# A change to a kernel

A Trainium2 kernel in raw Bass. Each change is traced through the code before it is run; then its result is given, and at the end why.

## The inputs

From the reference program:

~~~python
kernel_name = 'mk_seq_preln_d2_jaxref_r4_53f6dd'
~~~

The reference program's inputs, by name, type and shape:

~~~text
L0_attn_x: float32 [4, 1024, 256]
L0_attn_ln_w: float32 [256]
L0_attn_ln_b: float32 [256]
L0_attn_Wi: float32 [64, 256]
L0_attn_bi: float32 [64]
L0_attn_Wf: float32 [64, 256]
L0_attn_bf: float32 [64]
L0_attn_Wz: float32 [64, 256]
L0_attn_bz: float32 [64]
L0_attn_Wo: float32 [64, 256]
L0_attn_bo: float32 [64]
L0_attn_Wp: float32 [256, 64]
L0_attn_bp: float32 [256]
L0_ffn_w12: float32 [8, 1024, 256]
L0_ffn_w3: float32 [8, 256, 512]
L0_ffn_gate_w: float32 [8, 256]
L1_attn_Q: float32 [64, 256, 16]
L1_attn_K: float32 [64, 256, 16]
L1_attn_V: float32 [64, 256, 16]
L1_attn_W: float32 [256, 64, 16]
L1_ffn_gate_w: bfloat16 [32, 256]
L1_ffn_bias: float32 [32]
L1_ffn_W1: bfloat16 [32, 256, 128]
L1_ffn_W3: bfloat16 [32, 256, 128]
L1_ffn_W2: bfloat16 [32, 128, 256]
L1_ffn_sw1: bfloat16 [128, 256]
L1_ffn_sw3: bfloat16 [128, 256]
L1_ffn_sw2: bfloat16 [256, 128]
~~~

## The kernel

This version passes the check below. Parts that the changes do not touch are left out, as marked.

~~~python
from contextlib import ExitStack
import concourse.bass as bass
from concourse import mybir
F32 = mybir.dt.float32
F32R = mybir.dt.float32r
BF16 = mybir.dt.bfloat16
I32 = mybir.dt.int32
U32 = mybir.dt.uint32
ALU = mybir.AluOpType
ACT = mybir.ActivationFunctionType
AX_X = mybir.AxisListType.X
P = 128
# ... lines 13 to 29 left out
        at = self.base + self.n
        self.eng.wait_ge(self.sem, at if self.i is None else self.i * self.per + at)
def network(nc, x_in, a_params, w12T, w3T, gate0T, wqkT, wvT, woT, swT, bias1, ewT, out):
    B, S, D = x_in.shape
    T = B * S
    NT = T // P
    KD = D // P
# ... lines 37 to 39 left out
    NH, DQ = wqkT.shape[2], wqkT.shape[3] // 2
    N = (a_params.shape[1] - 3 * D - 4 - 2 * KD) // (4 * KD)
    E1, I1 = bias1.shape[0], ewT.shape[1]
    K1 = 4
    C1 = 2 * (2 * 512) * K1 // E1
    G = 4
# ... lines 46 to 52 left out
    NPAIR = NH // 2
    QT = S // P
    NC2 = S // 512
    ATT_SCALE = (DQ / D) / DQ
    Z_SCALE = (DQ / D) ** 0.5 * (D / DQ) ** 0.5 / NH
# ... lines 58 to 69 left out
    with ExitStack() as ctx:
# ... lines 71 to 95 left out
        at = [arena_at]
        arena_end = arena_at + 4 * arena_size
        def place(name, shape, dt=F32):
            n = 2 if dt == BF16 else 4
            for s in shape[1:]:
                n *= s
            t = nc.alloc_sbuf_tensor_at(name, shape, dt, offset=at[0])
            at[0] += (n + 31) // 32 * 32
            assert at[0] <= arena_end, (name, at[0] - arena_end)
            return t
# ... lines 106 to 108 left out
        at[0] = x_at
        b_w12h = [place("b_w12h0", [P, E0 * 2 * H0], F32R)]
        assert at[0] <= arena_at
        at[0] = arena_at
        PS = ctx.enter_context(nc.psum_tensor("PS", [P, 8, 512], F32))
        b_w12T = place("b_w12T", [P, KD, E0 * 2 * H0])
        at[0] = arena_at
# ... lines 116 to 118 left out
        at[0] = after_weights - 4 * KH * E0 * D
# ... lines 120 to 124 left out
        at[0] = after_weights
# ... lines 126 to 149 left out
        RBUF = 4
        BY = 4
        SCAT0 = 16 * NT * K0 // RBUF
        at[0] = after_weights
        b_w12h.append(place("b_w12h1", [P, E0 * 2 * H0], F32R))
        at[0] = tiles_at = max(after_scan, at[0])
# ... lines 156 to 164 left out
        at[0] = tiles_at
# ... lines 166 to 168 left out
        at[0] = max(at[0], after_tiles)
# ... lines 170 to 186 left out
        b_nti = place("b_nti", [P, E0], I32)
        b_nt = place("b_nt", [P, E0])
        b_end = place("b_end", [P, E0])
        b_zrow = place("b_zrow", [P, E0])
        b_zrowi = place("b_zrowi", [P, E0], I32)
        b_te = place("b_te", [P, TILES0])
        b_ts = place("b_ts", [P, TILES0])
        b_tt = place("b_tt", [P, TILES0])
        b_tei = place("b_tei", [P, TILES0], I32)
# ... lines 196 to 208 stand in the diff
        TURNS = len(TURN_BANK)
        Y_BANK = 6
        at[0] = arena_at
        c_wo = [place(f"c_wo_{n}", [P, D]) for n in range(2)]
        c_xT = [place(f"c_xT{n}", [P, KD, S], F32R) for n in ("_hi", "_lo")]
        c_st = [[place(f"c_st{n}_{h}", [P, KD, P], F32R) for n in ("_hi", "_lo")] for h in range(2)]
        c_stf = [nc.alloc_sbuf_tensor_at(f"c_stf{h}", [P, KD, P], F32, offset=at[0] - 4 * KD * P * (3 - 2 * h)) for h in range(2)]
        c_maskq = place("c_maskq", [P, 512], BF16)
        c_maskk = place("c_maskk", [P, P], BF16)
        c_pick = place("c_pick", [P, NC2, 32])
        c_mr = place("c_mr", [QT, P], F32R)
        heads_at = at[0]
        c_q1 = [place(f"c_q1_{h}", [P, S], F32R) for h in range(2)]
        c_k1 = [place(f"c_k1_{h}", [P, S], F32R) for h in range(2)]
        c_q2 = [place(f"c_q2_{h}", [P, S], F32R) for h in range(2)]
        c_k2 = [place(f"c_k2_{h}", [P, S], F32R) for h in range(2)]
        c_v = place("c_v", [P, QT, NH * DQ])
        c_vh = [place(f"c_vh_{h}", [P, QT, DQ]) for h in range(2)]
        c_p = place("c_p", [P, P_SIZE])
        c_den = [[place(f"c_den_{h}", [P, 512]) for h in range(2)], [place("c_den_late", [P, 512])] * 2]
        c_max = place("c_max", [P, QT])
# ... lines 230 to 249 stand in the diff
        r_th = place("r_th", [P, G, E1])
        r_sc = place("r_sc", [P, G, E1])
        r_sel = place("r_sel", [P, G, E1])
# ... lines 253 to 258 stand in the diff
        r_sum = place("r_sum", [P, E1], BF16)
        r_gsum = place("r_gsum", [P, E1])
        r_tmp = place("r_tmp", [P, G, K1, E1])
        r_wd = place("r_wd", [P, G, E1])
        r_ws = place("r_ws", [P, G, 1])
        r_pos = place("r_pos", [P, G, K1])
        r_skip = place("r_skip", [P, G, K1])
        r_slot = [place(f"r_slot{n}", [P, G, K1], U32) for n in range(2)]
        assert at[0] <= top_at, at[0] - top_at
        at[0] = arena_at
        EBUF = 8
        YBUF = 4
        d_sth = [place(f"d_sth{j}", [I1, GT]) for j in range(2)]
        d_sh = [place(f"d_sh{j}", [I1, GT]) for j in range(2)]
# ... lines 273 to 275 left out
        here, at[0] = at[0], top_at
        d_wb = place("d_wb", [P, EBUF, 3 * D], BF16)
        d_eth = place("d_eth", [I1, 2, C1])
        at[0] = here
        d_wf = place("d_wf", [P, EBUF, 3 * D], F32R)
        d_xeT = [place(f"d_xeT{n}", [P, 2, KD, C1], F32R) for n in ("_hi", "_lo")]
        d_eh = place("d_eh", [I1, 2, C1])
        d_ehs = [place(f"d_eh{n}", [I1, 2, C1], F32R) for n in ("_hi", "_lo")]
# ... lines 284 to 286 left out
        at[0] = acc_at
        d_xT = [place(f"d_xT{g}", [P, KD, GT]) for g in range(NG)]
        assert at[0] <= r_at, at[0] - r_at
        at[0] = arena_at
# ... lines 291 to 299 left out
        s_pass = sem("wait_passed")
# ... lines 301 to 331 left out
        s_scat = [sem(f"rows_scattered{n}") for n in range(RBUF)]
# ... lines 333 to 359 left out
        s_cqk = sem("c_qk_ready")
        s_cqs = sem("c_qk_hi_ready")
# ... lines 362 to 371 left out
        s_cP = sem("c_probs_ready")
        s_cPu = sem("c_probs_multiplied")
        s_cPa = sem("c_probs_added")
# ... lines 375 to 468 left out
        def batch_order(route, nxt):
            heads = []
            for hd in range(NH):
                follows, more, zs = nxt or hd < NH - 1, nxt or hd < NH - 2, hd >= 2
                fetch = nxt and hd == NH - 2
                order = ["M4", "M5", "M6"] * follows + ["X0", "X1", "D"] * fetch + ["M7"] * follows
                order += ["Z2", "Z3"] * (zs and hd % 2 == 1) + ["M8"] * follows + ["D"] * (hd > 0 and not fetch)
                order += ["M9", "M10", "M11"] * follows + ["X2", "X3"] * fetch + ["T"] * follows
                order += ["N0", "N1", "N2", "N3"] * more + ["Z0", "Z1"] * (zs and hd % 2 == 0)
# ... lines 478 to 507 left out
        def splits(b, hd=0):
            return isinstance(b, int) and b == 0 and hd < NH
# ... lines 510 to 525 left out
        def _(sp):
# ... lines 527 to 539 left out
            sp.sem_inc(s_pass, 1)
# ... lines 541 to 555 left out
            sp.sem_inc(s_pass, 1)
# ... lines 557 to 559 left out
            for n in range(RBUF):
                sp.wait_ge(s_scat[n], SCAT0)
# ... lines 562 to 588 left out
            def stage_v(head, h):
                sp.dma_start(c_vh[h][:, :, :], c_v[:, :, bass.ds(head * DQ, DQ)]).then_inc(s_cvh[h], 16)
            def stage_max(H, h, use):
                sp.wait_ge(s_turn[use[0]], use[1] + 1)
                sp.dma_start(c_q2[h][DQ:DQ + 1, :].rearrange("a (t q) -> a t q", t=QT).bitcast(F32),
                             c_mr[:, :].bitcast(F32)).then_inc(s_cm, 16)
            def stage_wo(hp, n):
                sp.dma_start(c_wo[n][:, :], woT[:, bass.ds(hp, 1), :].rearrange("p a d -> p (a d)")).then_inc(s_cwo, 16)
            def spread_inverses(H, h, table):
                r, turn = table["D"]
                sp.wait_ge(s_turn[r], turn + 1)
                for c in range(NC2):
# ... lines 601 to 603 left out
                sp.dma_start(c_rrow[h * DQ:(h + 1) * DQ, :], rden[h:h + 1, :].broadcast_to([DQ, S])).then_inc(s_crl, 16)
            def store_xT(g, table):
                for name in ("U0", "U1"):
                    r, turn = table[name]
                    sp.wait_ge(s_turn[r], turn + 1)
                    sp.sem_inc(s_pass, 1)
                sp.dma_start(xT_d[bass.ds(g, 1), :, :, :].rearrange("a p k t -> (a p) k t"), r_xT[:, :, :]).then_inc(s_dxs, 16)
            def head_operands(b, hp, h, nxt, route, tables):
                hd = hp * 2 + h
# ... lines 613 to 619 stand in the diff
                        if splits(b):
                            sp.wait_ge(s_cws, 32 * min(hd + 2, NH))
                        stage_weights((hd + 3) % NH, 1 - h, not splits(b, hd + 3))
                        if splits(b, hd + 2):
                            store_weights(hd + 2, h)
                if hd:
                    spread_inverses(H - 1, 1 - h, tables[hd])
                if route and hd - 1 in ROUTE_AT:
                    store_xT(b * 2 + (ROUTE_AT.index(hd - 1) - 2), tables[hd - 1])
                if nxt or hd + 1 < NH:
                    stage_max(H + 1, 1 - h, tables[hd]["T"])
                if h == 1 and (nxt or hd + 1 < NH):
                    sp.wait_ge(s_cz, (b * NPAIR + hp) * (QT // 2) + QT)
                    stage_wo((hp + 1) % NPAIR, 1 - hp % 2)
            def batch_operands(b, route, nxt):
# ... lines 635 to 638 left out
                sp.sem_inc(s_pass, 1)
                for hp in range(NPAIR):
                    for h in range(2):
                        head_operands(b, hp, h, nxt, route, tables)
# ... lines 643 to 650 left out
            sp.dma_start(r_swb[:, :], swT).then_inc(s_dl, 16)
# ... lines 652 to 654 left out
            sp.wait_ge(s_cqk, NC2)
# ... lines 656 to 677 left out
            for n in range(2):
                sp.wait_ge(s_scat[n], SCAT0 + 16 * NT * K1 // 2)
# ... lines 680 to 693 left out
        def _(pool):
# ... lines 695 to 729 left out
            for g in range(NG):
                n = g % RBUF
                pool.wait_ge(s_bslot, g + 1)
                for q in range(G):
                    for k in range(K0):
                        pool.indirect_dma_start(
                            routed0, bass.IndirectOffsetOnAxis(ap=b_slot[n][:, q, k:k + 1], axis=0),
                            b_rows[n][:, q, :], None).then_inc(s_scat[n], 16)
                if g:
                    pool.wait_ge(s_scat[(g - 1) % RBUF], (g - 1) // RBUF * (16 * G * K0) + 16 * G * K0)
# ... lines 740 to 743 left out
            pool.sem_inc(s_pass, 1)
            def add_rows(n, r):
                if not (isinstance(n, int) and n == 0):
# ... lines 747 to 749 left out
                pool.sem_inc(s_pass, 1)
# ... lines 751 to 764 left out
            for c in range(NC2):
                st.done(pool.memset(c_pick[:, c, :].rearrange("p (n s) -> p n s", s=NC2)[:, :, c], 1.0))
# ... lines 767 to 772 left out
            def copy_k(H, h):
                pool.wait_ge(s_cqs, H * 6 + 6)
                pool.sem_inc(s_pass, 1)
                pool.tensor_copy(c_k2[h][0:DQ, :], c_k1[h][0:DQ, :].bitcast(F32)).then_inc(s_ck2, 1)
            def scatter_rows(g, n, at):
                for j in at:
                    pool.indirect_dma_start(
                        routed1, bass.IndirectOffsetOnAxis(ap=r_slot[n][:, j // K1, j % K1:j % K1 + 1], axis=0),
                        r_rows[n][:, j // K1, :], None, bounds_check=E1 * C1 - 1, oob_is_err=False).then_inc(s_scat[n], 16)
            def head_adds(b, hd, nxt, route):
                h = hd % 2
                H = b * NH + hd
# ... lines 785 to 791 stand in the diff
                        continue
                    pool.wait_ge(s_cP, H * len(BLOCKS) + (m + 1 + STB))
                    if j == 0:
                        pool.wait_ge(s_cD, H + 1)
                        pool.sem_inc(s_pass, 1)
                        pool.tensor_copy(den[:, :], p).then_inc(s_cPa, 1)
# ... lines 798 to 804 stand in the diff
                        pool.tensor_tensor(den[:, off:], den[:, off:], p, ALU.add).then_inc(s_cPa, 1)
                    if route and m % 3 == 2:
                        for n, a in enumerate(ROUTE_AT):
                            k = (hd - a - 6) * 4 + m // 3
                            if 0 <= k < G * K1:
                                if k == 0:
                                    pool.wait_ge(s_dslot, b * 2 + (n - 1))
                                    pool.sem_inc(s_pass, 1)
                                scatter_rows(b * 2 + (n - 2), n, [k])
# ... lines 814 to 817 left out
            for dst, cols in ((r_gwT[:, :, :].rearrange("p k e -> p (k e)"), slice(0, KD * E1)),
                              (r_s1T[:, :, :, :].rearrange("p k a i -> p (k a i)"), slice(KD * E1, KD * E1 + KD * 2 * I1)),
                              (r_s2T[:, :], slice(KD * E1 + KD * 2 * I1, KD * E1 + KD * 2 * I1 + D))):
                pool.tensor_copy(dst, r_swb[:, cols]).then_inc(s_dcast, 1)
# ... lines 822 to 827 left out
            for n in range(2):
                pool.wait_ge(s_dslot, NG - 1 + n)
                scatter_rows(NG - 2 + n, n, range(G * K1))
            def add_rows(e, half, q):
                j = q % 2
                if not (isinstance(half, int) and half == 0):
                    pool.wait_ge(s_dyst[j], half * 32)
                for a in range(C1 // P):
                    pool.wait_ge(s_dye, e * 2 + (a + 5))
                    pool.sem_inc(s_pass, 1)
# ... lines 838 to 846 left out
        def _(act):
# ... lines 848 to 884 left out
            def scan_exps(p, n):
                act.wait_ge(s_ascan, p * 3 + (n + 1))
                m = (a_fs, a_is, a_c[p])[n]
                act.activation(m[:, :], m[:, :], (ACT.Exp, ACT.Exp, ACT.Tanh)[n]).then_inc(s_aexp, 1)
# ... lines 889 to 892 left out
            def router_exp(g):
                act.wait_ge(s_bgap, g + 1)
                act.activation(b_ex[:, :], b_gap[:, :], ACT.Exp).then_inc(s_bex, 1)
# ... lines 896 to 955 left out
            def take_y(n, r):
                act.wait_ge(s_by, n + 1)
                act.wait_ge(s_btk, n + 3)
                if not (isinstance(n, int) and n < BY):
                    act.wait_ge(s_bst, n * 16 - 16 * (BY - 1))
                act.sem_inc(s_pass, 1)
                act.activation(b_y[:, r, :], PS[:, 6 + r % 2, 0:D], ACT.Identity, bias=zeros[:, 0:1],
                               scale=b_wt[:, r:r + 1]).then_inc(s_bye, 1)
            def tile_step(n, r):
                tanh_half(n, r % 2)
                take_hidden(n - 1, 1 - r % 2)
                if not (isinstance(n, int) and n == TILES0 - 1):
                    take_rows(n + 1, 1 - r % 2)
                take_y(n - 1, (r - 1) % BY)
# ... lines 970 to 984 left out
            take_y(TILES0 - 1, (TILES0 - 1) % BY)
            finish_stage(act, 1)
            for m in c_q2 + c_k2:
                st.done(act.activation(m[DQ:P, :], zeros[DQ:P, 0:1].broadcast_to([P - DQ, S]), ACT.Copy))
# ... lines 989 to 992 left out
                act.wait_ge(s_cw[h], nth * 16 + 16)
                act.activation(c_st[h][0][:, :, :], c_stf[h][:, :, :], ACT.Copy).then_inc(s_wh, 1)
            def high_v(a):
                act.wait_ge(s_gwv, 32)
                cols = slice(a * 512, (a + 1) * 512)
                act.activation(c_wv[0][:, :, cols], c_wvf[:, :, cols], ACT.Copy).then_inc(s_wh, 1)
            def make_xn(batch, g):
                act.wait_ge(s_stat, g + 4 if isinstance(batch, int) and batch == 0 else 6)
# ... lines 1001 to 1006 stand in the diff
                                   scale=rstds[:, bass.ds(t, 1)]).then_inc(s_cxn, 1)
            def rows_of(b, g, n):
                act.wait_ge(s_stat, b + 6)
                if not (isinstance(g, int) and g < 2):
                    act.wait_ge(s_scat[n], g * (8 * G * K1) + (SCAT0 - 8 * n * G * K1))
                act.sem_inc(s_pass, 1)
                for q in range(G):
                    t = g * G + q
                    act.activation(r_rows[n][:, q, 0:D], tile_of(t, 0), ACT.Identity, bias=shifts[:, bass.ds(t, 1)],
                                   scale=rstds[:, bass.ds(t, 1)]).then_inc(s_dxn, 1)
            def last_rows(n):
                act.wait_ge(s_stat, B + (6 + n))
                act.wait_ge(s_scat[n], (NG - 2 + n) * (8 * G * K1) + (SCAT0 - 8 * n * G * K1))
                act.sem_inc(s_pass, 1)
# ... lines 1021 to 1024 left out
            def take_xT(batch, g, table):
                for k in range(KD):
                    act.wait_ge(s_ctp, batch * (KD * S // GT) + (g * KD + k + 1))
                    act.activation(c_xT[0][:, k, g * GT:(g + 1) * GT], PS[:, TURN_BANK[table[f"X{g * KD + k}"][0]], :], ACT.Copy).then_inc(s_cxh, 1)
            def take_v(batch, a, table):
                for t in range(QT):
                    r = table[f"V{a * QT + t}"][0]
                    act.wait_ge(s_cv, batch * (2 * QT) + (a * QT + t + 1))
                    act.activation(c_v[:, t, a * 512:(a + 1) * 512], PS[:, TURN_BANK[r], :], ACT.Copy).then_inc(s_turn[r], 1)
                for n in range(QT - TURNS, QT):
                    r, turn = table[f"V{a * QT + n}"]
                    act.wait_ge(s_turn[r], turn + 1)
                act.sem_inc(s_cve, 1)
            def take_max(H, table):
                act.wait_ge(s_cmT, H + 1)
                if not (isinstance(H, int) and H == 0):
                    act.wait_ge(s_cm, H * 16)
# ... lines 1042 to 1048 stand in the diff
                    dst = yT[h * DQ:(h + 1) * DQ, c * 512:(c + 1) * 512].rearrange("p (t a q) -> p t a q", a=2, q=DQ)[:, :, a, :]
                    act.activation(dst, PS[a * DQ:(a + 1) * DQ, Y_BANK, c * 256:(c + 1) * 256].rearrange("p (t q) -> p t q", q=DQ),
                                   ACT.Copy).then_inc(s_cyn, 1)
            def split_hi(H, h, c, part):
                cols = slice(c * 512, (c + 1) * 512)
                act.wait_ge(s_cqk, H * NC2 + (c + 1))
                dst, src = ((c_q1[h][DQ:P, cols], PS[0:DQ, 0, :]), (c_q1[h][0:DQ, cols], PS[0:DQ, 0, :]),
                            (c_k1[h][0:DQ, cols], PS[DQ:P, 0, :]))[part]
                act.activation(dst, src, ACT.Copy).then_inc(s_cqs, 1)
# ... lines 1058 to 1066 stand in the diff
                    act.wait_ge(s_dxs, g * 16)
                for k in range(KD):
                    act.wait_ge(s_dtp, g * KD + (k + 1))
                    r = table[f"U{k}"][0]
                    act.activation(r_xT[:, k, :], PS[:, TURN_BANK[r], :], ACT.Copy).then_inc(s_turn[r], 1)
            def take_logits(g, table):
                act.wait_ge(s_dsc, g + 1)
                r = table["U2"][0]
                act.activation(r_th[:, :, :].rearrange("p g e -> p (g e)"), PS[:, TURN_BANK[r], 0:G * E1], ACT.Tanh, scale=0.5).then_inc(s_turn[r], 1)
            def head_exps(b, hp, h, nxt, route, tables):
                hd = hp * 2 + h
                pair = b * NPAIR + hp
                H = b * NH + hd
                fetch = nxt and hd == NH - 2
                follows, more = nxt or hd + 1 < NH, nxt or hd + 2 < NH
                table = tables[hd]
                def splits_hi(c, *parts):
                    for part in parts * more:
                        split_hi(H + 2, h, c, part)
                probabilities(H, h, 3)
                if hd:
                    take_y(H - 1, pair + (h - 1), 1 - h, 1, c_yT[hp % 2 if h else 1 - hp % 2])
                for m in (4, 5):
                    probabilities(H, h, m)
                if fetch:
                    take_xT(b + 1, 0, table)
# ... lines 1093 to 1114 stand in the diff
                        probabilities(H + 1, 1 - h, m)
                if splits(b, hd + 3):
                    high_qk(H + 3, pair + (1 + h), 1 - h)
                if nxt and NH - 4 <= hd < NH - 2:
                    make_xn(b + 1, hd - (NH - 4))
                if route:
                    for n, a in enumerate(ROUTE_AT):
                        if hd == a:
                            take_rows_xT(b * 2 + (n - 2), table)
                        if hd == a + 1:
                            take_logits(b * 2 + (n - 2), table)
            def batch_exps(b, route, nxt):
                tables = batch_turns(b)
                for hp in range(NPAIR):
                    for h in range(2):
                        head_exps(b, hp, h, nxt, route, tables)
                take_y(b * NH + (NH - 1), b * NPAIR + (NPAIR - 1), 1, 1, c_yT[1])
# ... lines 1132 to 1163 left out
            take_max(0, first_turns())
            take_first_v(14, 15)
            for m in range(STB):
# ... lines 1167 to 1205 left out
            def take_y(e, half, q, reused=True):
                act.wait_ge(s_dey, e + (EBUF + 1))
                act.wait_ge(s_dgt, e * 2 + (2 * EBUF + 2))
                if reused:
                    act.wait_ge(s_dyst[q % 2], half * 32 - 32)
                act.sem_inc(s_pass, 1)
                for a in range(C1 // P):
                    act.activation(d_y[:, q % YBUF, a, :], PS[:, 4 + q % 2, a * D:(a + 1) * D], ACT.Identity,
                                   bias=zeros[:, 0:1], scale=d_gate[:, q, a:a + 1]).then_inc(s_dye, 1)
# ... lines 1215 to 1227 left out
            for e in range(2, E1):
# ... lines 1229 to 1233 left out
                take_y(e - 2, (e - 2) // 2, (e - 2) % EBUF, e - 2 >= YBUF)
# ... lines 1235 to 1237 left out
            for e in range(E1 - 2, E1):
                take_y(e, e // 2, e % EBUF)
# ... lines 1240 to 1243 left out
        def _(dve):
# ... lines 1245 to 1448 left out
            def tile_step(n, r):
# ... lines 1450 to 1456 left out
                if not (isinstance(n, int) and n == TILES0 - 1):
                    low_rows(n + 1, 1 - j)
                if not (isinstance(n, int) and n < BY):
                    dve.wait_ge(s_bst, n * 16 - 16 * (BY - 1))
                    dve.sem_inc(s_pass, 1)
# ... lines 1462 to 1515 left out
            def low_xT(batch, g, table):
                for k in range(KD):
                    r = table[f"X{g * KD + k}"][0]
                    dve.wait_ge(s_cxh, batch * (KD * S // GT) + (g * KD + k + 1))
                    dve.tensor_tensor(c_xT[1][:, k, g * GT:(g + 1) * GT], PS[:, TURN_BANK[r], :],
                                      c_xT[0][:, k, g * GT:(g + 1) * GT].bitcast(F32), ALU.subtract).then_inc(s_turn[r], 1)
            def split_lo(H, h, c, k):
                cols = slice(c * 512, (c + 1) * 512)
                dst, rows, hi = ((c_q2[h][0:DQ, cols], slice(0, DQ), c_q1[h]), (c_k1[h][DQ:P, cols], slice(DQ, P), c_k1[h]))[k]
                dve.wait_ge(s_cqs, H * 6 + (c * 3 + k + 2))
                dve.tensor_tensor(dst, PS[rows, 0, :], hi[0:DQ, cols].bitcast(F32), ALU.subtract).then_inc(s_cks, 1)
# ... lines 1527 to 1534 left out
            def maximum(H, n, table, name):
# ... lines 1536 to 1546 left out
                dve.sem_inc(s_pass, 1)
# ... lines 1548 to 1552 left out
            def normalise_y(pair, yT):
                dve.wait_ge(s_cyn, pair * (4 * NC2) + 6 * NC2)
                dve.wait_ge(s_crl, pair * 32 + 32)
                dve.sem_inc(s_pass, 1)
                dve.tensor_tensor(yT[:, :], yT[:, :], c_rrow[:, :], ALU.mult).then_inc(s_cym, 1)
            def normalise_first(pair, yT):
                dve.wait_ge(s_cyn, pair * (4 * NC2) + 4 * NC2)
                dve.wait_ge(s_crl, pair * 32 + 16)
                dve.sem_inc(s_pass, 1)
                dve.tensor_tensor(yT[0:DQ, :], yT[0:DQ, :], c_rrow[0:DQ, :], ALU.mult)
            def normalise_last(H, pair, yT):
                dve.wait_ge(s_cyn, pair * (4 * NC2) + 6 * NC2)
                for c in range(NC2):
                    cols = slice(c * 512, (c + 1) * 512)
                    dve.wait_ge(s_cD, H + (3 + c + 1))
                    dve.tensor_tensor(yT[DQ:P, cols], yT[DQ:P, cols], PS[DQ:P, 4 + c, :], ALU.mult).then_inc(s_cym, 1)
            def add_z(b, pair, units, table):
                for n in units:
                    r = table[f"Z{n}"][0]
                    dve.wait_ge(s_cz, pair * (QT // 2) + (n + 1 + QT))
# ... lines 1573 to 1584 left out
            def choose_experts():
# ... lines 1586 to 1590 left out
                st.done(dve.tensor_copy(idx, r_ix[:, :, 0:K1]))
            def mark_experts():
                st.sync()
                st.done(dve.tensor_tensor(r_oh[:, :, :, :].rearrange("p g k e -> p (g k) e"),
                                          iota[:, 0:E1].rearrange("p (a e) -> p a e", a=1).broadcast_to([P, G * K1, E1]),
                                          r_idx[:, :, :].broadcast_to([P, G * K1, E1]), ALU.is_equal))
# ... lines 1597 to 1603 left out
            def prefixes(g, bank, turn):
                dve.wait_ge(s_dpre, g + 1)
                pre = PS[:, bank, 0:G * E1].rearrange("p (g e) -> p g e", g=G)
                for k in range(K1):
                    ins = dve.tensor_tensor(r_tmp[:, :, k, :], r_oh[:, :, k, :], pre, ALU.mult)
                    if k < K1 - 1:
# ... lines 1610 to 1638 left out
            def head_steps(b, hp, h, nxt, route, tables):
                hd = hp * 2 + h
                pair = b * NPAIR + hp
                H = b * NH + hd
                fetch = nxt and hd == NH - 2
                follows, more, zs = nxt or hd + 1 < NH, nxt or hd + 2 < NH, hd >= 2
                table = tables[hd]
                def maxima(*chunks):
                    for n in chunks * follows:
                        maximum(H + 1, n, table, "M")
                def maxima_ahead(*chunks):
                    for n in chunks * more:
                        maximum(H + 2, n, table, "N")
# ... lines 1652 to 1676 left out
                maxima(4, 5, 6)
                if fetch:
                    low_xT(b + 1, 0, table)
                if fetch:
                    invert(H - 1, 1 - h, table)
                maxima(7)
                if h == 1 and zs:
                    add_z(b, pair - 1, (2, 3), table)
                maxima(8)
                if hd and not fetch:
                    invert(H - 1, 1 - h, table)
                routing(1)
                if splits(b) and 5 <= hd + 3 < NG:
                    load_moments(hd + 3)
                if fetch:
                    maxima(9, 10, 11)
                    low_xT(b + 1, 1, table)
                    for k in range(2):
                        split_lo(H + 2, h, 0, k)
                else:
# ... lines 1697 to 1711 stand in the diff
                    add_z(b, pair - 1, (0, 1), table)
                if splits(b, hd + 3):
                    low_qk(H + 3, 1 - h)
                routing(4)
            def batch_steps(b, route, nxt):
                tables = batch_turns(b)
                for hp in range(NPAIR):
                    for h in range(2):
                        head_steps(b, hp, h, nxt, route, tables)
                pair = b * NPAIR + (NPAIR - 1)
                if nxt:
                    invert(b * NH + (NH - 1), 1, tables[NH])
                    normalise_y(pair, c_yT[1])
                    add_z(b, pair, range(QT // 2), tables[NH])
# ... lines 1726 to 1728 left out
                    dve.sem_inc(s_pass, 1)
                    batch_moments(b)
                else:
                    columns = ident[:, :].rearrange("p (g s) -> p g s", s=32)[:, :, 0:NC2]
                    dve.wait_ge(s_cxh, B * (KD * S // GT))
                    st.done(dve.tensor_copy(c_spread[:, :, :, :], columns.rearrange("p g (c o) -> p g c o", o=1).broadcast_to([P, 4, NC2, DQ])))
                    normalise_first(pair, c_yT[1])
                    st.sync()
                    invert(b * NH + (NH - 1), 1, tables[NH])
                    normalise_last(b * NH + (NH - 1), pair, c_yT[1])
                    leave_stage(dve)
                    for g in range(QT // G):
                        add_z(b, pair, (2 * g, 2 * g + 1), tables[NH])
# ... lines 1742 to 1744 left out
                        dve.sem_inc(s_pass, 1)
# ... lines 1746 to 1751 left out
            def first_lo(H, c):
                for k in range(2):
                    split_lo(H, H, c, k)
# ... lines 1755 to 1769 left out
            for h in range(2):
                st.done(dve.memset(c_k2[h][DQ:DQ + 1, :].bitcast(F32), 1.0))
# ... lines 1772 to 1822 left out
            def low_rows(e, q, half, reused):
                j = q % 2
                if reused:
                    dve.wait_ge(s_dyst[j], half * 32 - 16 * EBUF + 32)
                    dve.sem_inc(s_pass, 1)
# ... lines 1828 to 1832 left out
            def gate_hidden(e, q, eighth, ahead):
# ... lines 1834 to 1839 left out
                if ahead:
                    low_rows(e + 2, (q + 2) % EBUF, eighth * (EBUF // 2) + (q + 2) // 2, not isinstance(e, int) or e + 2 >= EBUF)
# ... lines 1842 to 1858 left out
            for sums, loaded, count, ready in ((d_acc, s_x, 48, None), (d_acc1, s_sum, 16 * (E1 // EBUF) + 16, s_x4)):
                for g in range(NG):
# ... lines 1861 to 1864 left out
                    else:
                        if g == 0:
                            st.sync()
                            dve.sem_inc(s_pass, 1)
                        dve.tensor_tensor(x, x, sums[:, g * G:(g + 1) * G, :].rearrange("p q d -> p (q d)"), ALU.add).then_inc(s_x4, 1)
        @block.tensor
        def _(pe):
# ... lines 1872 to 1893 left out
            def projections(p, tiles):
                pe.wait_ge(s_ah, p + 1)
                for n in tiles:
                    b, t = n // QT, n % QT
                    if n >= 2 or p:
                        pe.wait_ge(s_x1, p * (2 * QT) + (n - 1))
                    else:
                        pe.wait_ge(s_axT, GP * KD)
                    pe.matmul(PS[:, 4 + n % 2, 0:D], a_h[p][:, t * P:(t + 1) * P], a_wpT[b], start=True, stop=True).then_inc(s_ay, 1)
# ... lines 1903 to 1935 left out
            for g in range(GP):
                projections(0, range(g * 4, g * 4 + 4))
# ... lines 1938 to 1948 left out
            for g in range(1, NG):
# ... lines 1950 to 1954 left out
                if g <= 2:
                    projections(1, range((g - 1) * QT, g * QT))
# ... lines 1957 to 1965 left out
            def transpose_rows(n, half, j):
                pe.wait_ge(s_bin[j], half * 16 + 16)
                if not (isinstance(n, int) and n == 0):
# ... lines 1969 to 1972 left out
            def hidden(n, j, c, e):
                if c == 0:
                    pe.wait_ge(s_btl, n + 1)
                    pe.wait_ge(s_bhid, n + 1)
                    pe.sem_inc(s_pass, 1)
# ... lines 1978 to 1988 left out
            def second_layer(n, j, e):
                pe.wait_ge(s_bhT, n + 1)
                pe.wait_ge(s_bye, n + 1)
                pe.sem_inc(s_pass, 1)
# ... lines 1993 to 2010 left out
                    transpose_rows(n + 1, *half, 1 - j)
                second_layer(n - 1, 1 - j, expert_of(n - 1))
            LOOPS = (TILES0 - 2) // 2
            with pe.Fori(0, LOOPS) as i:
                for j in (1, 0):
                    tile_products(i * 2 + (2 - j), (i + 1,), j)
            for n in range(LOOPS * 2 + 1, TILES0):
                tile_products(n, ((n + 1) // 2,) if n + 1 < TILES0 else (), n % 2)
            last = TILES0 - 1
# ... lines 2020 to 2027 stand in the diff
            pe.sem_inc(s_cz, QT)
            for r in range(TURNS):
                pe.sem_inc(s_turn[r], 1)
            parts = ((0, 0), (1, 0), (0, 1))
            def transpose_x(batch, g, table):
                pe.wait_ge(s_cxn, batch * QT + (g + 1) * G)
                for k in range(KD):
                    r, turn = table[f"X{g * KD + k}"]
                    pe.wait_ge(s_turn[r], turn)
                    for q in range(G):
                        ins = pe.transpose(PS[:, TURN_BANK[r], q * P:(q + 1) * P], xn[g][:, q, k * P:(k + 1) * P], ident[:, :])
# ... lines 2039 to 2045 left out
            def values(batch, a, table, tiles=range(QT)):
# ... lines 2047 to 2050 left out
            def project(H, nth, h, step):
                c, n = step // len(parts), step % len(parts)
                w, x = parts[n]
                if step == 0 and isinstance(H, int) and H < NH:
# ... lines 2055 to 2057 left out
                if n == 0 and not (isinstance(H, int) and H * 4 + 2 * c == 0):
# ... lines 2059 to 2076 left out
            def scores_t(H, h, m):
                c, j = BLOCKS[m]
                off = 512 - WIDTH[m]
                skip = P if WIDTH[m] == P else 0
                q = slice(c * 512 + off - skip, (c + 1) * 512)
                n = WIDTH[m] + skip
                bank = ST_BANK[m % STB]
                diagonal = j * P >= c * 512
                if m == 0:
                    pe.wait_ge(s_cm, H * 16 + 16)
                    pe.wait_ge(s_ck2, H + 1)
                pe.wait_ge(s_cP, H * len(BLOCKS) + (m + 1))
                pe.matmul(PS[:, bank, 0:n], c_k1[h][:, j * P:(j + 1) * P], c_q1[h][:, q], start=True, stop=False)
                ins = pe.matmul(PS[:, bank, 0:n], c_k2[h][:, j * P:(j + 1) * P], c_q2[h][:, q], start=False, stop=not diagonal)
                if not diagonal:
                    ins.then_inc(s_cT, 1)
            def mask_t(*blocks):
                for m in blocks:
                    skip = P if WIDTH[m] == P else 0
                    pe.matmul(PS[:, ST_BANK[m % STB], skip:skip + P], identb[:, :], c_maskk[:, :], start=False, stop=True).then_inc(s_cT, 1)
            def outputs(H, nth, h, m):
                c, j = BLOCKS[m]
                t0 = max(0, j - 4 * c)
# ... lines 2100 to 2112 stand in the diff
                        ins = pe.matmul(PS[g * 32:(g + 1) * 32, TURN_BANK[use[0]], 0:P], c_pick[:, c, :], c_den[c][h][:, g * P:(g + 1) * P],
                                        start=(c == 0), stop=(c == NC2 - 1))
                ins.then_inc(s_cD, 1)
            def spread_on_chip(H, use):
                pe.wait_ge(s_turn[use[0]], use[1] + 1)
                for c in range(NC2):
                    for g in range(4):
                        ins = pe.matmul(PS[DQ:P, 4 + c, g * P:(g + 1) * P], c_spread[:, g, c, :], c_rden[1][:, :], start=True, stop=True)
                    ins.then_inc(s_cD, 1)
            def z_of(pair, q, n, use):
                pe.wait_ge(s_turn[use[0]], use[1])
                pe.wait_ge(s_cwo, pair * 16 + 16)
                for a in range(2):
                    t = 2 * n + a
                    ins = pe.matmul(PS[:, TURN_BANK[use[0]], a * D:(a + 1) * D], c_yT[q][:, t * P:(t + 1) * P],
# ... lines 2128 to 2152 left out
            def head_products(b, hp, h, nxt, route, tables):
                hd = hp * 2 + h
                pair = b * NPAIR + hp
                H = b * NH + hd
                fetch = nxt and hd == NH - 2
                follows, more, zs = nxt or hd + 1 < NH, nxt or hd + 2 < NH, hd >= 2
                table = tables[hd]
                def maxima(*chunks):
                    for n in chunks * follows:
                        scores(H + 1, 1 - h, n, table[f"M{n}"])
                def maxima_ahead(*chunks):
                    for n in chunks * more:
                        scores(H + 2, h, n, table[f"N{n}"])
                def projections(*steps):
                    for n in steps * more:
                        project(H + 2, pair + 1, h, n)
                def z_units(*units):
# ... lines 2170 to 2176 stand in the diff
                        outputs(H, pair, h, m)
                scores_t(H, h, 3)
                mask_t(3)
                maxima(4)
                scores_t(H, h, 4)
                maxima(5)
                scores_t(H, h, 5)
                maxima(6)
                if fetch:
                    transpose_x(b + 1, 0, table)
                    denominators(H - 1, 1 - h, table["D"])
                    outputs_of(0)
                    maxima(7, 8)
                else:
                    projections(0)
                    maxima(7)
                    projections(1)
                    if h == 1:
                        z_units(2, 3)
                    projections(2)
                    maxima(8)
                    if hd:
                        denominators(H - 1, 1 - h, table["D"])
                    outputs_of(0)
                scores_t(H, h, 6)
                maxima(9)
                scores_t(H, h, 7)
                maxima(10)
                scores_t(H, h, 8)
                mask_t(8)
                maxima(11)
# ... lines 2208 to 2236 stand in the diff
                if route:
                    for n, a in enumerate(ROUTE_AT):
                        g = b * 2 + (n - 2)
                        if hd == a:
                            transpose_rows3(g, n, table)
                        if hd == a + 1:
                            for k in range(KD):
                                r, turn = tables[a][f"U{k}"]
# ... lines 2245 to 2252 left out
            def batch_products(b, route, nxt):
                tables = batch_turns(b)
                for hp in range(NPAIR):
                    for h in range(2):
                        head_products(b, hp, h, nxt, route, tables)
                pair = b * NPAIR + (NPAIR - 1)
# ... lines 2259 to 2262 left out
                if nxt:
                    values(b + 1, 0, table, range(1, QT))
                    pe.wait_ge(s_cym, pair + 1)
                else:
                    spread_on_chip(b * NH + (NH - 1), table["D"])
                for n in range(QT // 2):
                    if not nxt and n % 2 == 0:
                        pe.wait_ge(s_cym, pair + (1 + n // 2))
                    z_of(pair, 1, n, table[f"Z{n}"])
# ... lines 2272 to 2314 left out
            for m in range(STB):
                scores_t(0, 0, m)
            mask_t(0, 1, 2)
# ... lines 2318 to 2382 left out
            def hidden(e, q):
# ... lines 2384 to 2386 left out
                for a in range(2):
                    for k in range(KD):
                        c = a * D + k * I1
                        for n in range(2):
                            ins = pe.matmul(PS[:, 2 + q % 2, a * C1:(a + 1) * C1], d_wf[:, q, c:c + I1], d_xeT[n][:, q % 2, k, :],
# ... lines 2392 to 2466 left out
~~~

## The check

Each version is built for the chip and then run in the instruction-level simulator with its race detector on. The run must end, and the outputs must be finite and agree with the reference within bounds. A version can fail by a data race, a semaphore race, a deadlock, NaN or inf, wrong values, a read of memory that it has not written, or a refusal by the build. The simulator fills memory that was never written with NaN and refuses most reads of bytes that still belong to an earlier tile. The race detector takes semaphore waits and drains, with what follows from them, as order. Queue order serves between TensorE's matmuls and transposes, except in the row-tile case below; on another engine it does not order a compute instruction's write after an earlier compute instruction's read, whatever the distance. It also counts as data races, when nothing orders them, two engines on one PSUM bank and 32-partition quadrant, reads included; two matmuls from different row tiles of one tiling mode into one bank and quadrant; and two Pool instructions in which different Q7 cores both read or both write the same 16 partitions, the cores being counted from each operand's start partition. A wait on an engine's compute instruction covers its earlier compute instructions. Most reads of SBUF or PSUM bytes last written under another tensor's name are refused, padding included.

## Change 1, to the kernel above

~~~diff
--- before.py
+++ after.py
@@ -196,13 +196,10 @@
         b_rowi = place("b_rowi", [P, TILES0], I32)
         BLOCKS = [(c, j) for c in range(NC2) for j in range(4 * (c + 1))]
         CHUNKS = [(t, c) for t in range(QT) for c in range(t // 4 + 1)]
-        ROUND = 4
-        ROUNDS = len(BLOCKS) // ROUND
+        FIRST_VISIT = 4
         WIDTH = [512 - max(0, j * P - c * 512) for c, j in BLOCKS]
-        R_SIZE = [sum(WIDTH[r * ROUND:(r + 1) * ROUND]) for r in range(ROUNDS)]
-        P_SIZE = R_SIZE[0] + R_SIZE[1]
-        R_AT = ((0, R_SIZE[0], 0), (R_SIZE[1], 0, R_SIZE[1]))
-        P_AT = [[R_AT[h][m // ROUND] + sum(WIDTH[m // ROUND * ROUND:m]) for m in range(len(BLOCKS))] for h in range(2)]
+        P_SIZE = sum(WIDTH)
+        P_AT = [sum(WIDTH[:m]) for m in range(len(BLOCKS))]
         ST_BANK = (4, 5, 1)
         STB = len(ST_BANK)
         TURN_BANK = (2, 3, 7)
@@ -230,20 +227,19 @@
         c_rden = [place(f"c_rden_{h}", [P, P]) for h in range(2)]
         c_rrow = place("c_rrow", [P, S])
         c_yT = [place(f"c_yT_{n}", [P, S]) for n in range(2)]
-        xn = [None, place("xn1", [P, G, D])]
-        c_spread = nc.alloc_sbuf_tensor_at("c_spread", [P, 4, NC2, DQ], F32, offset=at[0] - 4 * G * D)
+        c_spread = place("c_spread", [P, 4, NC2, DQ])
         after_heads = at[0]
-        R_BYTES = 27200
+        R_BYTES = 24576
         at[0] = top_at = (arena_end - 4 * 2 * KD * NH * DQ) // 32 * 32
         c_wv = [place(f"c_wv{n}", [P, KD, NH * DQ], F32R) for n in ("_hi", "_lo")]
         c_wvf = nc.alloc_sbuf_tensor_at("c_wvf", [P, KD, NH * DQ], F32, offset=at[0] - 4 * KD * NH * DQ)
         at[0] = r_at = top_at - R_BYTES
         assert after_heads <= r_at
-        r_swb = place("r_swb", [P, KD * E1 + KD * 2 * I1 + D], BF16)
         r_gwT = place("r_gwT", [P, KD, E1])
         r_s1T = place("r_s1T", [P, KD, 2, I1])
         r_s2T = place("r_s2T", [P, D])
         r_bias = place("r_bias", [P, 1, E1])
+        xn = [None, nc.alloc_sbuf_tensor_at("xn1", [P, G, D], F32, offset=at[0])]
         r_rows = [place(f"r_rows{n}", [P, G, W_ROW]) for n in range(2)]
         xn[0] = nc.alloc_sbuf_tensor_at("xn0", [P, G, D], F32, offset=at[0])
         r_xT = place("r_xT", [P, KD, GT])
@@ -253,6 +249,7 @@
         r_top = place("r_top", [P, G, 8])
         r_ix = place("r_ix", [P, G, 8], U32)
         r_idx = place("r_idx", [P, G * K1, 1])
+        r_swb = nc.alloc_sbuf_tensor_at("r_swb", [P, KD * E1 + KD * 2 * I1 + D], BF16, offset=at[0])
         r_oh = place("r_oh", [P, G, K1, E1])
         r_ohf = place("r_ohf", [P, G, E1])
         r_ohs = place("r_ohs", [P, G, E1], BF16)
@@ -613,7 +610,7 @@
                 H = b * NH + hd
                 if nxt or hd + 1 < NH:
                     if hd + 1 < NH:
-                        sp.wait_ge(s_cPu, H * len(BLOCKS) + 2 * ROUND)
+                        sp.wait_ge(s_cPu, H * len(BLOCKS) + len(BLOCKS))
                         stage_v(hd + 1, 1 - h)
                     if nxt or hd + 3 < NH:
                         sp.wait_ge(s_cqk, H * NC2 + 2 * NC2)
@@ -785,7 +782,7 @@
                 for m, (c, j) in enumerate(BLOCKS):
                     off = max(0, j * P - c * 512)
                     den = c_den[c][h]
-                    done, p = H * len(BLOCKS) + (m + 2 * ROUND), c_p[:, P_AT[h][m]:P_AT[h][m] + WIDTH[m]]
+                    done, p = H * len(BLOCKS) + (m + len(BLOCKS)), c_p[:, P_AT[m]:P_AT[m] + WIDTH[m]]
                     if c > 0 and j == 0:
                         if nxt or hd + 1 < NH:
                             copy_k(H + 1, 1 - h)
@@ -798,7 +795,7 @@
                     elif j == 1 and c > 0:
                         pool.wait_ge(s_cD, H + 2)
                         pool.sem_inc(s_pass, 1)
-                        pool.tensor_tensor(den[:, :], c_p[:, P_AT[h][m - 1]:P_AT[h][m - 1] + WIDTH[m - 1]], p, ALU.add).then_inc(s_cPa, 2)
+                        pool.tensor_tensor(den[:, :], c_p[:, P_AT[m - 1]:P_AT[m - 1] + WIDTH[m - 1]], p, ALU.add).then_inc(s_cPa, 2)
                     else:
                         pool.wait_ge(s_cPa, done)
                         pool.sem_inc(s_pass, 1)
@@ -1001,6 +998,9 @@
                 if g == 0 and not (isinstance(batch, int) and batch <= 1):
                     act.wait_ge(s_dxs, batch * 32 - 32)
                     act.sem_inc(s_pass, 1)
+                if g == 1 and not (isinstance(batch, int) and batch <= 1):
+                    act.wait_ge(s_scat[0], (batch - 1) * (16 * G * K1) + SCAT0)
+                    act.sem_inc(s_pass, 1)
                 for q in range(G):
                     t = batch * QT + (g * G + q)
                     act.activation(xn[g][:, q, :], tile_of(t, 0), ACT.Identity, bias=shifts[:, bass.ds(t, 1)],
@@ -1042,7 +1042,7 @@
                 r = table["T"][0]
                 act.activation(c_mr[:, :], PS[0:QT, TURN_BANK[r], 0:P], ACT.Copy, scale=-1.0).then_inc(s_turn[r], 1)
             def take_y(H, pair, h, c, yT):
-                act.wait_ge(s_cPu, H * len(BLOCKS) + (2 * ROUND + (4, len(BLOCKS))[c]))
+                act.wait_ge(s_cPu, H * len(BLOCKS) + (len(BLOCKS) + (4, len(BLOCKS))[c]))
                 if h == 0 and c == 0:
                     act.wait_ge(s_cz, pair * (QT // 2) + QT // 2)
                 for a in range(2):
@@ -1058,9 +1058,9 @@
             def probabilities(H, h, m):
                 skip = P if WIDTH[m] == P else 0
                 act.wait_ge(s_cT, H * len(BLOCKS) + (m + 1))
-                act.wait_ge(s_cPu, H * len(BLOCKS) + (m // ROUND * ROUND + ROUND))
-                act.wait_ge(s_cPa, H * len(BLOCKS) + (m // ROUND * ROUND + ROUND))
-                act.activation(c_p[:, P_AT[h][m]:P_AT[h][m] + WIDTH[m]], PS[:, ST_BANK[m % STB], skip:skip + WIDTH[m]], ACT.Exp,
+                act.wait_ge(s_cPu, H * len(BLOCKS) + (FIRST_VISIT if m < FIRST_VISIT else len(BLOCKS)))
+                act.wait_ge(s_cPa, H * len(BLOCKS) + (m + 2 if m == FIRST_VISIT else m + 1))
+                act.activation(c_p[:, P_AT[m]:P_AT[m] + WIDTH[m]], PS[:, ST_BANK[m % STB], skip:skip + WIDTH[m]], ACT.Exp,
                                scale=ATT_SCALE).then_inc(s_cP, 1)
             def take_rows_xT(g, table):
                 if not (isinstance(g, int) and g == 0):
@@ -1093,22 +1093,22 @@
                 else:
                     splits_hi(0, 0, 1)
                 probabilities(H, h, 6)
-                take_y(H, pair, h, 0, c_yT[hp % 2])
                 probabilities(H, h, 7)
                 if not fetch:
                     splits_hi(0, 2)
+                take_y(H, pair, h, 0, c_yT[hp % 2])
                 probabilities(H, h, 8)
                 if fetch:
                     take_xT(b + 1, 1, table)
                     splits_hi(0, 0, 1, 2)
-                if follows:
-                    take_max(H + 1, table)
                 probabilities(H, h, 9)
                 for n, a in enumerate(ROUTE_AT * route):
                     if hd == a:
                         rows_of(b, b * 2 + (n - 2), n)
                 for m in (10, 11):
                     probabilities(H, h, m)
+                if follows:
+                    take_max(H + 1, table)
                 splits_hi(1, 0, 1, 2)
                 if follows:
                     for m in (0, 1, 2):
@@ -1697,15 +1697,15 @@
                     maxima(9)
                     if more:
                         split_lo(H + 2, h, 0, 0)
-                    maxima(10, 11)
+                    maxima(10)
                     if more:
                         split_lo(H + 2, h, 0, 1)
+                    maxima(11)
                 routing(2)
-                maxima_ahead(0, 1)
+                maxima_ahead(0, 1, 2, 3)
                 if h == 0 and zs:
                     normalise_y(pair - 1, c_yT[1 - hp % 2])
                 routing(3)
-                maxima_ahead(2, 3)
                 for k in range(2 * more):
                     split_lo(H + 2, h, 1, k)
                 if h == 0 and zs:
@@ -2020,8 +2020,8 @@
             transpose_hidden(last, last % 2)
             second_layer(last, last % 2, expert_of(last))
             finish_stage(pe, 1)
-            pe.sem_inc(s_cPu, 2 * ROUND)
-            pe.sem_inc(s_cPa, 2 * ROUND)
+            pe.sem_inc(s_cPu, len(BLOCKS))
+            pe.sem_inc(s_cPa, len(BLOCKS))
             pe.sem_inc(s_cP, STB)
             pe.sem_inc(s_cyn, 2 * NC2)
             pe.sem_inc(s_cD, 2)
@@ -2100,13 +2100,13 @@
                 if m == 0:
                     pe.wait_ge(s_cvh[h], nth * 16 + 16)
                 pe.wait_ge(s_cP, H * len(BLOCKS) + (m + 1 + STB))
-                columns = c_p[:, P_AT[h][m]:P_AT[h][m] + WIDTH[m]].rearrange("p (t a q) -> p t a q", a=2, q=DQ)
+                columns = c_p[:, P_AT[m]:P_AT[m] + WIDTH[m]].rearrange("p (t a q) -> p t a q", a=2, q=DQ)
                 for a in range(2):
                     dst = PS[a * DQ:(a + 1) * DQ, Y_BANK, c * 256 + t0 * DQ:(c + 1) * 256].rearrange("p (t q) -> p t q", q=DQ)
                     ins = pe.matmul(dst, c_vh[h][:, j, :], columns[:, :, a, :], start=(j == 0), stop=(t0 == 3))
                 ins.then_inc(s_cPu, 1)
             def denominators(H, h, use):
-                pe.wait_ge(s_cPa, H * len(BLOCKS) + (2 * ROUND + len(BLOCKS)))
+                pe.wait_ge(s_cPa, H * len(BLOCKS) + (len(BLOCKS) + len(BLOCKS)))
                 pe.wait_ge(s_turn[use[0]], use[1])
                 for c in range(NC2):
                     for g in range(4):
@@ -2170,7 +2170,7 @@
                     for n in units * zs:
                         z_of(pair - 1, 1 - hp % 2, n, table[f"Z{n}"])
                 def outputs_of(r):
-                    for m in range(r * ROUND, (r + 1) * ROUND):
+                    for m in range(FIRST_VISIT) if r == 0 else range(FIRST_VISIT, len(BLOCKS)):
                         c, j = BLOCKS[m]
                         if j == 0:
                             pe.wait_ge(s_cyn, H * (2 * NC2) + (2 * c + 2 * NC2))
@@ -2208,29 +2208,28 @@
                 if fetch:
                     transpose_x(b + 1, 1, table)
                     projections(0, 1, 2)
-                outputs_of(1)
+                for m in (9, 10):
+                    scores_t(H, h, m)
+                mask_t(9, 10)
+                if not fetch:
+                    projections(3)
+                scores_t(H, h, 11)
+                mask_t(11)
+                if not fetch:
+                    projections(4, 5)
                 if follows:
                     transpose_max(H + 1, table)
-                for m in (9, 10, 11):
-                    scores_t(H, h, m)
-                mask_t(9, 10, 11)
                 if fetch:
                     for k in range(KD):
                         r, turn = table[f"X{KD + k}"]
                         pe.wait_ge(s_turn[r], turn + 1)
-                projections(3, 4)
-                maxima_ahead(0)
-                projections(5)
-                maxima_ahead(1)
-                maxima_ahead(2)
+                    projections(3, 4, 5)
+                maxima_ahead(0, 1, 2, 3)
+                outputs_of(1)
                 if follows:
-                    scores_t(H + 1, 1 - h, 0)
-                maxima_ahead(3)
-                if follows:
-                    for m in (1, 2):
+                    for m in (0, 1, 2):
                         scores_t(H + 1, 1 - h, m)
                     mask_t(0, 1, 2)
-                outputs_of(2)
                 if h == 0 and zs:
                     pe.wait_ge(s_cym, pair)
                     z_units(0, 1)
~~~

### Trace

1. The hunks, in order.
- Tables: `ROUND`, `R_AT` and the two-head `P_AT[h]` go. Tables, continued: `c_p` becomes one area for all blocks of a head, which every head reuses, `P_SIZE = sum(WIDTH)`.
- Layout: `xn1` leaves the heads area and overlays `r_rows0`; `c_spread` gets its own bytes; `R_BYTES` 27200 to 24576; `r_swb` overlays `r_oh`.
- SP: the `s_cPu` threshold before `stage_v`.
- Pool: `done` and the `c_p` indices.
- ACT: `make_xn` gains a wait on `s_scat[0]`; thresholds in `take_y` and `probabilities`; `take_y` goes after block 7, `take_max` after block 11.
- DVE: `maxima(11)` after the second `split_lo`; `maxima_ahead` in one call.
- PE: bases of `s_cPu` and `s_cPa`, `denominators`, `outputs_of`, order at the end of a head.

2. Shapes. D=256, KD=2, I1=128, C1=256 and E1=32 fit the bank slices; S=1024, DQ=64 fit the two-chunk code. `BLOCKS` has 4+8=12 entries. Widths are 512, 384, 256, 128, then 512 five times, 384, 256, 128: 4608 columns against 1280+2048=3328 before. Growth is 5120 bytes.

3. Space. The heads area changes by +5120, -4096 (`xn1`) and +2048 (`c_spread`), so +3072; `r_at` rises 2624, and 448 bytes of slack are needed. The arena bounds are left out, so that total cannot be formed. For the r area: 3456 up to `r_bias`, 4096 for `r_xT`, 1536 for th, sc and sel, 320 for top, ix and idx, 2048+512+256 for the one-hots, 64+128+2048+512+32+64+64+128 for the rest: 15264, plus 32*`W_ROW`. The limit 24576 permits `W_ROW` up to 290, since `place` rounds each `r_rows` up to 32 bytes; D is 256 and `W_ROW` is not printed. No overflow is shown.

4. Does `r_swb` fit and live correctly over `r_oh`? 64+512+256=832 BF16 elements are 1664 bytes; `r_oh` is 2048. The DMA writes it and Pool reads it in three `tensor_copy` casts before its head loops. `r_oh` is first written by DVE in routing, in a later batch. Pool's `s_cPa` increments come after the casts, PE's `denominators` waits on them, and DVE uses that result in `invert`. The overwrite is ordered behind the casts by that chain.

5. `xn1` over `r_rows0`, write side. `rows_of(b, b*2+(n-2), n)` routes batch b-1 during b. `make_xn(0,1)` and `make_xn(1,1)` run before any routed row exists. `make_xn(2,1)` runs in b=1 at hd=NH-3. G*K1=16 scatters give 256 per batch; group 0 scattered in b=1 brings `s_scat[0]` to SCAT0+256. The wait is `(batch - 1) * (16 * G * K1) + SCAT0` = SCAT0+256. For batch 3 it is SCAT0+512, again the full total of all scatters issued on that semaphore. This satisfies the Trainium skill's DMA rule that only the full count says all engines are finished.

6. Can that wait hang? Pool issues scatters with k=(hd-a-6)*4+m//3, ending at hd=a+9. `ROUTE_AT` is left out. Even if a+9 were NH-3, Pool needs only `s_cP` of that head, all issued by ACT before `make_xn`. No circle is visible.

7. `xn1`, read side. PE transposes `xn[1]` in `transpose_x(b+1,1)`; ACT's `take_xT` waits on `s_ctp` after them, before `rows_of` of the next batch writes `r_rows[0]`. What of the columns from D to `W_ROW`? `xn1` covers 4096 contiguous bytes, so the tails of rows q=0..2 are overwritten. The writer of the tails is left out. If it rewrites them for each group, nothing is stale; a once-only fill would be refused. This remains open, without evidence of a fault.

8. `probabilities` against readers of the preceding head. Base of `s_cPu` is 12, so after block m of head H-1 it is H*12+m+1. For m<4 the wait is H*12+4, for m>=4 H*12+12: every prior read is covered. On Pool, blocks 0..3 add 1 each, block 4 adds nothing, block 5 adds 2. So block 4 needs H*12+6, exactly `m + 2`; block 5 needs 6 and has 6; block 11 has 12. `done` = H*12+12+m agrees, `denominators` wants H*12+24. First head: all thresholds are at most 12 and met by the base.

9. Does PE stall for ever? Next head's block 4 on ACT needs all outputs of the previous head; PE issues `outputs_of(1)` before `scores_t(H + 1, ...)`. `outputs_of(1)` needs blocks 4..11 in `c_p`; `scores_t` 9, 10, 11 need blocks 6, 7, 8, and ACT reaches 6 and 7 without waiting on anything later in PE. `take_y(H, c=0)` now stands before block 8 and waits for H*12+16, produced by `outputs_of(0)` ahead of `scores_t` 6. Clear.

10. `projections(3)` reuses bank 0 after `split_lo` of chunk 0. DVE runs both halves after maxima 9 and 10; the second awaits `split_hi` part 2, after ACT's block 7. PE has issued M10, M11 and scores 7 by then. The turn order M9, M10, M11, T, N0..N3 matches PE and DVE. With three turn banks N2 waits for T's eviction by `take_max`, now after block 11; scores 11 precedes T on PE, so ACT gets there.

11. Fetch head (hd=NH-2). PE: `transpose_x(1)`, projections 0..2, scores 9..11, `transpose_max`, X turns, projections 3..5. ACT: blocks 6, 7, `take_y`, 8, `take_xT`, splits, 9. Scores 11 needs only block 8, and the X turns are freed by DVE after `s_cxh`. It proceeds.

12. Operand overwrites. `split_hi` part 2 overwrites `c_k1[h]` chunk 0, read by blocks up to m=7; ACT waits for `s_cT` of block 7 first. Chunk 1 is overwritten after block 11. In bank 6, `outputs` of c=1 waits `s_cyn` >= H*4+6, which `take_y(c=0)` gives; the next head waits H*4+8. PE and ACT never share the bank unordered. `mask_t(9, 10)` comes before scores 11, in banks 4 and 5, keeping `s_cT` counts in block order.

13. `stage_v` waits H*12+12, meaning head H-1 finished with `c_vh[1-h]`. `c_spread` no longer shares with `xn1`, and its write precedes `spread_on_chip` as before.

14. Forecast. Every printed count agrees with its new base, and no printed wait can be circular. The riskiest new access is the `xn1` write over `r_rows0`, closed by the `s_scat[0]` wait; the unprinted row tails and 448 bytes of slack are what is left. A pass is expected.

Verdict before the run: it passes the check (chance of passing: 76 in 100).

### Result

The version passed the check. It also gave the right result on a Trainium2 chip.

## Why change 1 passed

A near version failed with a data race:

~~~text
RaceCondition: Single-core race (core 0)
WRITE(c_k1_0_141) without proper synchronization with prior op READ(c_k1_0_141) which is PE instruction #2152, but this WRITE is only synchronized with PE instructions through #2142.
Prior Instruction I-19052 :  PE Matmult wait:S[c_probs_ready]>=7 out=[dt.float32@PS_set+2048:[[4096, 128], [1, 512]]] in=[dt.float32r@c_q1_0_139_set+512:[[1024, 128], [1, 512]], dt.float32r@c_k1_0_141_set+256:[[1024, 128], [1, 128]]] start_tensor_calc=True stop_tensor_calc=False tile_size=(128, 128) tile_position=(0, 0) 
[cut]
~~~

From that version to this one:

~~~diff
--- before.py
+++ after.py
@@ -1092,8 +1092,10 @@
                     take_xT(b + 1, 0, table)
                 else:
-                    splits_hi(0, 0, 1, 2)
+                    splits_hi(0, 0, 1)
                 probabilities(H, h, 6)
+                probabilities(H, h, 7)
+                if not fetch:
+                    splits_hi(0, 2)
                 take_y(H, pair, h, 0, c_yT[hp % 2])
-                probabilities(H, h, 7)
                 probabilities(H, h, 8)
                 if fetch:
@@ -1693,7 +1695,11 @@
                         split_lo(H + 2, h, 0, k)
                 else:
-                    for k in range(2 * more):
-                        split_lo(H + 2, h, 0, k)
-                    maxima(9, 10, 11)
+                    maxima(9)
+                    if more:
+                        split_lo(H + 2, h, 0, 0)
+                    maxima(10)
+                    if more:
+                        split_lo(H + 2, h, 0, 1)
+                    maxima(11)
                 routing(2)
                 maxima_ahead(0, 1, 2, 3)
@@ -2203,15 +2209,13 @@
                     transpose_x(b + 1, 1, table)
                     projections(0, 1, 2)
-                scores_t(H, h, 9)
+                for m in (9, 10):
+                    scores_t(H, h, m)
+                mask_t(9, 10)
                 if not fetch:
                     projections(3)
-                scores_t(H, h, 10)
-                mask_t(9, 10)
-                if not fetch:
-                    projections(4)
                 scores_t(H, h, 11)
                 mask_t(11)
                 if not fetch:
-                    projections(5)
+                    projections(4, 5)
                 if follows:
                     transpose_max(H + 1, table)
~~~

The tightest place is the reuse of `c_k1[h]` chunk 0. `split_hi` part 2 writes `c_k1[h][0:DQ, cols]` for head H+2, while TensorE still reads columns 0 to 511 for blocks (1,0) to (1,3), which are m=4 to 7.

In this version `probabilities(H, h, 7)` precedes `splits_hi(0, 2)`. Its `act.wait_ge(s_cT, H * len(BLOCKS) + (m + 1))` asks for H*12+8, so blocks 6 and 7 have been read. The DVE half, `split_lo` with k=1, waits for `s_cqs` at (H+2)*6+3, as it is called with H+2, the increment of that ACT write, and so inherits the order.

The near version ran `splits_hi(0, 0, 1, 2)` after block 5, whose wait is H*12+6 and covers blocks 0 to 5 only. The message fits: output +2048 is bank 4, `c_q1` +512 is chunk 1, `c_k1` +256 is j=2, and `c_probs_ready` >= 7 is H=0, m=6. The writing instruction is not named; it is likely ACT's part 2. Parts 0 and 1 may stay early, since among the score blocks of `scores_t` `c_q1` chunk 0 serves only m=0 to 3.

The rule comes from the check and the message: a write needs a wait that covers the earlier read on another engine. The kernel before the change had block 7 ahead of part 2 as well.

The trace in hindsight. Step 12 decided it: "ACT waits for `s_cT` of block 7 first" is the order the near version lacked. Step 14 instead called the `xn1` overlay the riskiest access.

Step 6 is false in "Pool needs only `s_cP` of that head": the printed lines also wait on `s_cD`, `s_cPa`, `s_dslot` and, in `copy_k`, `s_cqs`. Step 10 is false in "both halves after maxima 9 and 10": the first `split_lo` comes after `maxima(9)` and before `maxima(10)`.

Steps 3, 6 and 7 rested on left-out lines (`W_ROW`, the slack, `ROUTE_AT`, the row tails), and step 4 partly on unseen call order. The pass settles, for the check, the 448 bytes and the row tails of step 7.

To carry over. When the exponentials and operand splits of an attention head are reordered, find the last score block that reads the chunk being overwritten, and check that the wait for that block's `s_cT` count precedes the write.
